# A change to a kernel

A Trainium2 kernel in raw Bass. Each change is traced through the code before it is run; then its result is given, and at the end why.

## The inputs

From the reference program:

~~~python
kernel_name = 'mk_decoder_postln_d1_seqx_r4_be1f2b'
~~~

The reference program's inputs, by name, type and shape:

~~~text
x: float32 [16, 128, 256]
ctx_1024: float32 [16, 128, 256]
L0_attn_Wq: float32 [256, 256]
L0_attn_bq: float32 [256]
L0_attn_Wk: float32 [256, 256]
L0_attn_bk: float32 [256]
L0_attn_Wv: float32 [256, 256]
L0_attn_bv: float32 [256]
L0_attn_Wo: float32 [256, 256]
L0_attn_bo: float32 [256]
L0_attn_ln_g: float32 [256]
L0_attn_ln_b: float32 [256]
L0_xattn_Wq: float32 [256, 256]
L0_xattn_bq: float32 [256]
L0_xattn_Wk: float32 [256, 256]
L0_xattn_bk: float32 [256]
L0_xattn_Wv: float32 [256, 256]
L0_xattn_bv: float32 [256]
L0_xattn_Wo: float32 [256, 256]
L0_xattn_bo: float32 [256]
L0_ffn_wg1: float32 [256, 64]
L0_ffn_bg1: float32 [64]
L0_ffn_wg2: float32 [64, 8]
L0_ffn_w_in: float32 [8, 256, 512]
L0_ffn_w_out: float32 [8, 512, 256]
~~~

## The kernel

This version passes the check below. Parts that the changes do not touch are left out, as marked.

~~~python
from contextlib import ExitStack
import numpy as np
import concourse.bass as bass
from concourse import mybir
f32 = mybir.dt.float32
f16 = mybir.dt.float16
bf16 = mybir.dt.bfloat16
ACT = mybir.ActivationFunctionType
ALU = mybir.AluOpType
AX = mybir.AxisListType
NB, S, D = 16, 128, 256
NH, DH = 16, 16
NE, HID, G = 8, 512, 64
P = 128
# ... lines 15 to 20 left out
EARLY = 10
HALVES = 2
TW = HALVES * P
MAXT = (2 * NB * S + NE * (TW - 1)) // TW
FULL = -(-(2 * S * EARLY - NE * (TW - 1)) // TW)
NX = 7
CAP = NB * S + TW
RW = D + 6
RB, RG, RI = D, D + 2, D + 4
# ... lines 30 to 35 left out
def decoder_layer(nc, x, ctx, wpack, rows, vecs, wg1, bg1, wg2, w_in, w_out, out):
    bkt = nc.dram_tensor("bkt", (NE * CAP + TW, RW), f32).ap()
    parts = nc.dram_tensor("parts", (SPARE + 2 * NB * S, D), f32).ap()
    es = ExitStack()
    with es:
        def sb(name, shape, dt=f32):
            return es.enter_context(nc.sbuf_tensor(name, shape, dt))
        def pair(name, shape, dt=f32):
            return [sb(f"{name}{i}", shape, dt) for i in range(2)]
        def sem(name):
            return es.enter_context(nc.semaphore(name))
# ... lines 47 to 58 left out
        weights = sb("weights", [P, 4096])
        wh = weights[:, 0:KC * NHL // 2].bitcast(f16).rearrange("p (k n) -> p k n", k=KC)
        wl = weights[:, KC * NHL // 2:KC * NHL].bitcast(f16).rearrange("p (k n) -> p k n", k=KC)
        wf = weights[:, KC * NHL:KC * (NHL + NFL)].rearrange("p (k n) -> p k n", k=KC)
        scratch = sb("scratch", [P, 4096])
        stage = scratch[:, 0:KC * NHL].rearrange("p (k n) -> p k n", k=KC)
        XC = pair("XC", [P, 2 * KC, P])
        XCTh = pair("XCTh", [P, 2 * KC, P], f16)
        XCTl = pair("XCTl", [P, 2 * KC, P], f16)
        XB = pair("XB", [P, D])
        QV = pair("QV", [P, 2 * D])
        qmax = pair("qmax", [P, NH])
        QS = pair("QS", [P, D])
        QE = pair("QE", [P, D])
        qsum = pair("qsum", [P, NH])
        qrec = pair("qrec", [P, NH])
        kmax = pair("kmax", [P, KC])
# ... lines 76 to 78 left out
        krec = pair("krec", [P, KC])
        QKT = pair("QKT", [P, 2 * KC, P])
        ST = pair("ST", [P, KC, P])
        OT = pair("OT", [P, KC, P])
# ... lines 83 to 86 left out
        R = pair("R", [P, 2, D])
        R1, R2 = ([r[:, k, :] for r in R] for k in range(2))
        X1 = pair("X1", [P, D])
        X1T = pair("X1T", [P, KC, P])
        K2 = pair("K2", [P, KC, P])
        V2 = pair("V2", [P, NH, 32])
# ... lines 93 to 100 left out
        NT = pair("NT", [P, 2, KC, P])
        O2T = [t[:, 0, :, :] for t in NT]
        REC = sb("REC", [P, NB, RW])
        X2T = pair("X2T", [P, KC, P])
        rows_all = sb("rows_all", [P, NB, D])
        EX = [rows_all[:, 8 * p:8 * p + 8, :].rearrange("q b d -> q (b d)")
              .rearrange("q (u j t) -> q u j t", u=4, j=4) for p in range(2)]
        TX = [rows_all[:].rearrange("p b d -> p (b d)")[:, HALVES * RW * k:HALVES * RW * (k + 1)]
              .rearrange("p (f w) -> p f w", f=HALVES) for k in range(NX)]
        XR = [scratch[:, EARLY * P + D * k:EARLY * P + D * (k + 1)] for k in range(3)] + [sb("XR3", [P, D])[:]]
# ... lines 111 to 115 left out
        GG = scratch[0:G, 0:EARLY * P].rearrange("g (b t) -> g b t", t=P)
# ... lines 117 to 122 left out
        second = sb("second", [P, NB])
        LG = sb("LG", [P, EARLY, NE])
        PLC = sb("PLC", [P, EARLY + 1, NE])
        lower = sb("lower", [P, NE, NE])
        along_i = sb("along_i", [P, 32], mybir.dt.int32)
        along = sb("along", [P, 32])
# ... lines 129 to 131 left out
        spare_i = sb("spare_i", [P, MAXT, HALVES], mybir.dt.int32)
        spare_f = sb("spare_f", [P, MAXT, HALVES])
        down8 = sb("down8", [P, NE])
# ... lines 135 to 140 stand in the diff
        selh = sb("selh", [P, NB + 1, NE], f16)
        over = sb("over", [P, NE, NE])
# ... lines 143 to 148 left out
        end = sb("end", [P, NE])
# ... lines 150 to 153 left out
        dest = sb("dest", [P, 2, NB], mybir.dt.int32)
        pad = sb("pad", [P, NE], mybir.dt.int32)
        spot = HALVES * RW * NX
        free = rows_all[:].rearrange("p b d -> p (b d)")[:, spot:]
# ... lines 158 to 163 stand in the diff
        texp = sb("texp", [P, MAXT], mybir.dt.int32)
        base = sb("base", [P, MAXT], mybir.dt.int32)
        mine = sb("mine", [P, HALVES, 2])
        picked = sb("picked", [P, 2, HALVES, 2])
# ... lines 168 to 170 left out
        EWF = [scratch[:, 2048 + 1024 * p:3072 + 1024 * p] for p in range(2)]
        TXh = [t[:].bitcast(f16).rearrange("p (c t) -> p c t", c=KC) for t in (QS[0], QS[1])]
        TXl = [t[:].bitcast(f16).rearrange("p (c t) -> p c t", c=KC) for t in (XB[0], XB[1])]
        HF = [scratch[:, 1024 * k:1024 * k + 1024].rearrange("p (h t) -> p h t", h=HC) for k in range(2)]
        HH = [t[:].bitcast(f16).rearrange("p (h t) -> p h t", h=HC) for t in QV]
        HL = [t[:].rearrange("p k d -> p (k d)").bitcast(f16).rearrange("p (h t) -> p h t", h=HC) for t in R]
        Y = [t[:].rearrange("p c t -> p (c t)").rearrange("p (f d) -> p f d", f=HALVES) for t in QKT]
# ... lines 178 to 182 left out
        bank = [es.enter_context(nc.psum_tensor(f"bank{i}", [P, 512], f32)) for i in range(8)]
# ... lines 184 to 190 left out
        s_prep = sem("s_prep")
# ... lines 192 to 209 left out
        s_nat, s_mx, s_mT_ps, s_mT = sem("s_nat"), sem("s_mx"), sem("s_mT_ps"), sem("s_mT")
        s_sc, s_ex, s_pv = sem("s_sc"), sem("s_ex"), sem("s_pv")
        s_ln, s_rec, s_nt, s_two, s_o2T = sem("s_ln"), sem("s_rec"), sem("s_nt"), sem("s_two"), sem("s_o2T")
        s_ao2, s_r2, s_x2, s_x2T, s_x2sb = sem("s_ao2"), sem("s_r2"), sem("s_x2"), sem("s_x2T"), sem("s_x2sb")
        s_gg, s_l_ps = sem("s_gg"), sem("s_l_ps")
        s_gh, s_gcp = sem("s_gh"), sem("s_gcp")
        s_ewld = [sem(f"s_ewld{q}") for q in range(2)]
        s_sel, s_cnt_ps, s_spare = sem("s_sel"), sem("s_cnt_ps"), sem("s_spare")
        s_lcp, s_pcp = sem("s_lcp"), sem("s_pcp")
# ... lines 219 to 225 stand in the diff
        s_yld = [sem(f"s_yld{g}") for g in range(NB // GT)]
        s_blank = sem("s_blank")
        s_ewh, s_ewl, s_up, s_hf = sem("s_ewh"), sem("s_ewl"), sem("s_up"), sem("s_hf")
        s_hh, s_hl, s_dn = sem("s_hh"), sem("s_hl"), sem("s_dn")
        s_put = [[sem(f"s_put{k}{f}") for f in range(HALVES)] for k in range(2)]
        s_fst, s_fve, s_frs = sem("s_fst"), sem("s_fve"), sem("s_frs")
        s_fy, s_outs = sem("s_fy"), sem("s_outs")
        s_fadd, s_fnm = sem("s_fadd"), sem("s_fnm")
# ... lines 234 to 240 stand in the diff
        def split3(pe, dst, a_h, a_l, b_h, b_l, n=KC):
            for c in range(n):
# ... lines 243 to 245 left out
        def one(word, emit):
            step, b = word.split(":")
            emit(step, int(b), int(b) % 2, int(b) // 2)
        def pipeline(head, order, emit, tail):
# ... lines 250 to 256 stand in the diff
            for word in tail.split():
                one(word, emit)
        block = es.enter_context(nc.Block())
        @block.sync
        def _(sp):
            sp.dma_start(vec[:], vecs).then_inc(s_vec_ld, 16)
            sp.dma_start(stage[:, :, 0:512], wpack[:, :, 0:512]).then_inc(s_w_ld[0], 16)
            def load(half, p):
                sp.dma_start(XC[p][:, 0:KC, :].rearrange("p k d -> p (k d)"), x_v[half, p]).then_inc(s_xld[p], 16)
                sp.dma_start(XC[p][:, KC:2 * KC, :].rearrange("p k d -> p (k d)"), ctx_v[half, p]).then_inc(s_cld[p], 16)
            load(0, 0)
            sp.dma_start(stage[:, :, CK:CK + D], wpack[:, :, CK:CK + D]).then_inc(s_w_ld[1], 16)
            sp.dma_start(rowb[:, RQV:RQV + 2 * D], rows[RQV:RQV + 2 * D].partition_broadcast(P)).then_inc(s_rows_ld, 16)
            load(0, 1)
# ... lines 271 to 279 left out
            def rows_of(first):
                return bkt[first, :].rearrange("(p f) w -> p f w", f=HALVES)
            blanks = blank[:].unsqueeze(1).to_broadcast([P, HALVES, RW])
            sp.wait_ge(s_blank, 4)
            sp.dma_start(rows_of(slice(NE * CAP, NE * CAP + TW)), blanks).then_inc(s_spare, 16)
            def emit(step, b, p, half):
                if step == "load" and past(b, 2):
                    sp.wait_ge(s_xcT, b - 1)
                    sp.wait_ge(s_xb, b - 1)
                    load(half, p)
                if step == "weights" and b >= 2:
                    if b >= 4:
                        sp.wait_ge(s_ewl, b - 3)
                    else:
                        sp.wait_ge(s_wsp_l, KC * 3)
# ... lines 295 to 301 stand in the diff
                first = sp.value_load(base[0:1, t:t + 1], min_val=0, max_val=NE * CAP)
                sp.dma_start(TX[t % NX], rows_of(bass.ds(first, TW))).then_inc(s_tld[t % NX], 16)
            sp.wait_ge(s_spare, 16)
            sp.wait_ge(s_pv, 4 * NB)
            sp.wait_ge(s_tables, 1)
            sp.wait_ge(s_scat[0], 16 * 2 * EARLY)
# ... lines 308 to 316 stand in the diff
            for t in range(FULL, MAXT):
                tile_load(t)
            for f in range(HALVES):
# ... lines 320 to 331 left out
        def _(pool):
# ... lines 333 to 339 left out
            for p in range(2):
                pool.memset(NM[p][:], 0.0).then_inc(s_cst, 1)
                pool.memset(V2[p][:], 0.0).then_inc(s_cst, 1)
# ... lines 343 to 363 left out
            pool.memset(blank[:, 0:RB], 0.0).then_inc(s_blank, 1)
            pool.memset(blank[:, RG:RW], 0.0).then_inc(s_blank, 1)
            pool.memset(blank[:, RB:RG], -1.0).then_inc(s_blank, 1)
            pool.iota(along_i[:], [[1, 32]], base=0, channel_multiplier=0).then_inc(s_cst, 1)
            pool.iota(ids_i[:], [[P, NB], [NB * S, 2]], base=SPARE, channel_multiplier=1).then_inc(s_cst, 1)
            pool.iota(spare_i[:], [[TW, MAXT], [P, HALVES]], base=0, channel_multiplier=1).then_inc(s_cst, 1)
# ... lines 370 to 377 left out
            def norm(n, p, b, src, dst, signal):
                power(n, p, b)
                pool.wait_ge(s_cstb, 6)
# ... lines 381 to 393 stand in the diff
                    if past(b, 2):
                        pool.wait_ge(s_qe, b - 1)
                    pool.tensor_tensor(QS[p][:].rearrange("p (h d) -> p h d", h=NH),
                                       QV[p][:, 0:D].rearrange("p (h d) -> p h d", h=NH),
                                       qmax[p][:].unsqueeze(2).to_broadcast([P, NH, DH]),
                                       ALU.subtract).then_inc(s_qs, 1)
                if step == "qn":
                    pool.wait_ge(s_qrec, b + 1)
                    pool.tensor_tensor(QE[p][:].rearrange("p (h d) -> p h d", h=NH),
                                       QE[p][:].rearrange("p (h d) -> p h d", h=NH),
                                       qrec[p][:].unsqueeze(2).to_broadcast([P, NH, DH]),
                                       ALU.mult).then_inc(s_qn, 1)
                if step == "xb":
# ... lines 407 to 410 left out
                    pool.tensor_tensor(XB[p][:], XC[p][:, 0:KC, :].rearrange("p k d -> p (k d)"), rowb[:, RO:RO + D], ALU.add)\
                        .then_inc(s_xb, 1)
                if step == "pw0":
# ... lines 414 to 416 left out
                if step == "n1":
# ... lines 418 to 420 left out
                    norm(1, p, b, R1[p], X1[p][:], s_x1)
                if step == "x1b":
# ... lines 423 to 428 left out
                    pool.tensor_tensor(XR[b % 4], X1[p][:], rowb[:, RO2:RO2 + D], ALU.add)\
                        .then_inc(s_x1b, 1)
                if step == "nr":
                    pool.wait_ge(s_cstb, 6)
                    pool.wait_ge(s_nt, b + 1)
                    pool.tensor_scalar(NT[p][:, 1, :, :], NT[p][:, 1, :, :], -1.0, 2.0, ALU.mult, ALU.add).then_inc(s_two, 1)
                    pool.wait_ge(s_two, b + 1)
                    pool.tensor_tensor(O2T[p], O2T[p], NT[p][:, 1, :, :], ALU.mult).then_inc(s_o2T, 1)
                if step == "pw2":
# ... lines 438 to 451 stand in the diff
                    pool.wait_ge(s_y, 2 * t + f + 1)
                    pool.nop(nofuse=True)
                    pool.indirect_dma_start(parts, bass.IndirectOffsetOnAxis(ap=home[:, t, f:f + 1], axis=0),
# ... lines 455 to 457 left out
            def sum_of_choices(g):
                rows = slice(GT * g, GT * g + GT)
                pool.wait_ge(s_yld[g], 32)
                pool.tensor_tensor(rows_all[:, rows, :], PT[0][:, rows, :], PT[1][:, rows, :], ALU.add).then_inc(s_fadd, 1)
# ... lines 462 to 468 left out
        def _(act):
            act.preload_act_table_set("natural_log_exp_and_others")
            def weights_high(q):
                cols = (slice(0, 512), slice(512, 768), slice(768, 1280))[q]
                act.wait_ge(s_w_ld[q], 16)
                act.activation(wh[:, :, cols], stage[:, :, cols], ACT.Copy, scale=PSCALE).then_inc(s_wsp_h, 1)
            weights_high(0)
            def gate_hidden(lo, hi):
                at = lo % EARLY
                act.wait_ge(s_gcp, hi)
                act.wait_ge(s_g_ld, 48)
                act.activation(GG[:, at:at + hi - lo, :], GG[:, at:at + hi - lo, :], ACT.Gelu,
                               bias=bg1_c[:], scale=2.0).then_inc(s_gg, 1)
            def copy(dst, src, signal, scale=1.0):
                act.activation(dst, src, ACT.Copy, scale=scale).then_inc(signal, 1)
            def emit(step, b, p, half):
# ... lines 485 to 518 left out
                if step == "OT":
# ... lines 520 to 522 left out
                    copy(OT[p][:], chunks(bank[B_O], KC), s_oT)
                if step == "X1T":
# ... lines 525 to 527 left out
                    copy(X1T[p][:], chunks(bank[B_X1], KC), s_x1sb)
                if step == "K2":
# ... lines 530 to 532 left out
                    for c in range(KC):
                        act.activation(K2[p][:, c, :], bank[B_KV][:, c * P:(c + 1) * P], ACT.Identity,
                                       bias=vec[:, VK2 + c:VK2 + c + 1], scale=1.0 / PSCALE).then_inc(s_k2, 1)
                if step == "V2":
# ... lines 537 to 539 left out
                    copy(V2[p][:].rearrange("p (i q) w -> p i (q w)", q=2).rearrange("p i (x d) -> p i x d", d=DH)[:, :, 0:4:3, :],
                         bank[B_KV][:, D:2 * D].rearrange("p (i q d) -> p i q d", q=2, d=DH), s_v2, 1.0 / PSCALE)
                if step == "QM0":
                    act.wait_ge(s_q2_ps, b + 1)
                    if past(b, 2):
                        act.wait_ge(s_sc, 4 * b - 4)
# ... lines 546 to 555 stand in the diff
                        act.wait_ge(s_sc, 4 * b - 4)
                    copy(MT[p][:], bank[B_MT][:, 0:P // 2].bitcast(bf16), s_mT)
# ... lines 558 to 564 left out
                if step == "lns":
                    act.wait_ge(s_pv, 4 * b + 4)
                    act.activation(LS[p][:], bank[B_PV][:, D:2 * D].rearrange("p (c t) -> p c t", c=KC), ACT.Ln).then_inc(s_ln, 1)
                if step == "rec":
                    act.wait_ge(s_ln, b + 1)
                    if past(b, 2):
                        act.wait_ge(s_nt, b - 1)
# ... lines 572 to 577 stand in the diff
                    act.activation(LE[:, rows, :], L[:, rows, :], ACT.Exp).then_inc(s_le, 1)
                if step == "second":
                    act.wait_ge(s_gap, b + 1)
                    rows = (slice(0, EARLY), slice(EARLY, NB))[b]
                    act.activation(second[:, rows], gap[:, rows], ACT.Exp).then_inc(s_second, 1)
                if step == "lcp":
                    act.wait_ge(s_l_ps, 1)
                    copy(LG[:].rearrange("p b e -> p (b e)"), LGP[0], s_lcp)
                if step == "pcp":
                    act.wait_ge(s_cnt_ps, 1)
                    copy(PLC[:].rearrange("p b e -> p (b e)"), PLP[0], s_pcp)
                if step == "X2T":
# ... lines 590 to 592 left out
                    copy(X2T[p][:], chunks(bank[B_X2], KC), s_x2sb)
                if step == "gcp":
                    act.wait_ge(s_gh, b + 1)
# ... lines 596 to 611 stand in the diff
                act.wait_ge(s_tT, t + 1)
                if t >= 2:
                    act.wait_ge(s_up, t - 1)
                copy(TXh[t % 2], chunks(bank[6 + t % 2], KC, TW), s_tTh)
            def hidden(t):
# ... lines 617 to 620 left out
                for g in range(2):
                    for dst, signal in ((HF, s_hf), (HH, s_hh)):
                        act.activation(dst[t % 2][:, 2 * g:2 * g + 2, :], chunks(bank[2 * (t % 2) + g], 2, TW),
# ... lines 624 to 632 left out
            for f in range(HALVES):
# ... lines 634 to 645 left out
        def _(dve):
            chain = [0]
            def small(op):
                chain[0] += 1
                op.then_inc(s_prep, 1)
                dve.wait_ge(s_prep, chain[0])
# ... lines 652 to 681 left out
            def stats(n, p, b, src):
# ... lines 683 to 690 left out
                dve.tensor_scalar(veps[n][p][:], mv[n][p][:, 1:2], grow, grow * EPS, ALU.mult, ALU.add).then_inc(s_ve[n], 1)
# ... lines 692 to 694 left out
            def choice(g, k):
                rows = groups[g]
                n = rows.stop - rows.start
                if g == 0:
                    dve.wait_ge(s_lcp, 1)
# ... lines 700 to 714 left out
                else:
                    dve.tensor_tensor(selh[:, rows, :], sel[:, 0, rows, :], sel[:, 1, rows, :], ALU.add).then_inc(s_sel, 1)
# ... lines 717 to 723 left out
            def second_gate(g):
                rows = groups[g]
                dve.wait_ge(s_second, g + 1)
                dve.tensor_tensor(REC[:, rows, RG + 1], second[:, rows], REC[:, rows, RG], ALU.mult).then_inc(s_rec_ok, 1)
            def destinations(g):
                rows = groups[g]
                n = rows.stop - rows.start
                if g == 0:
                    dve.wait_ge(s_pcp, 1)
# ... lines 733 to 736 left out
                small(dve.tensor_tensor(at_row[:, rows, :], place[:, 0:n, :], ecap[:].unsqueeze(1).to_broadcast([P, n, NE]), ALU.add))
                small(dve.tensor_tensor(spick[:, :, rows, :], sel[:, :, rows, :],
                                        at_row[:, rows, :].unsqueeze(1).to_broadcast([P, 2, n, NE]), ALU.mult))
                small(dve.tensor_reduce(dest_f[:, :, rows], spick[:, :, rows, :], AX.X, ALU.add))
                dve.tensor_copy(dest[:, :, rows], dest_f[:, :, rows]).then_inc(s_dest, 1)
                if g == 1:
                    small(dve.tensor_copy(total[:], place[:, n, :]))
                    dve.tensor_tensor(pad[:], total[:], ecap[:], ALU.add).then_inc(s_pad, 1)
            def over_steps(sizes, first, op):
                small(dve.tensor_tensor(over[:], sizes.unsqueeze(2).to_broadcast([P, NE, NE]),
                                        steps[:, first:first + NE].unsqueeze(1).to_broadcast([P, NE, NE]), op))
                small(dve.tensor_reduce(ntile[:], over[:], AX.X, ALU.add))
            def starts(first):
                small(dve.tensor_tensor(ahead[:], lower[:], ntile[:].unsqueeze(1).to_broadcast([P, NE, NE]), ALU.mult))
                small(dve.tensor_reduce(start[:], ahead[:], AX.X, ALU.add))
                if first:
# ... lines 753 to 772 stand in the diff
                over_steps(PLC[:, EARLY, :], 1, ALU.is_ge)
                starts(0)
                tables(0, FULL)
                small(dve.tensor_scalar(room[:], start[:], -1.0, float(FULL), ALU.mult, ALU.add))
                small(dve.tensor_scalar(room[:], room[:], 0.0, None, ALU.max))
                small(dve.tensor_tensor(used[:], room[:], ntile[:], ALU.min))
            def other_tiles():
                over_steps(total[:], 0, ALU.is_gt)
                small(dve.tensor_tensor(ntile[:], ntile[:], used[:], ALU.subtract))
                starts(FULL)
                tables(FULL, MAXT)
            def emit(step, b, p, half):
                first = isinstance(b, int) and b == 0
                if step == "XCTl":
                    dve.wait_ge(s_xcTh, b + 1)
                    dve.tensor_tensor(XCTl[p][:], chunks(bank[B_XC], 2 * KC), XCTh[p][:], ALU.subtract).then_inc(s_xcTl, 1)
# ... lines 789 to 796 left out
                if step == "qvsb":
# ... lines 798 to 803 left out
                    dve.scalar_tensor_tensor(QV[p][:], bank[B_QV][:, :], 1.0 / PSCALE, rowb[:, RQV:RQV + 2 * D],
                                             ALU.mult, ALU.add).then_inc(s_qv_sb, 1)
                if step == "kmax":
# ... lines 807 to 809 left out
                    dve.tensor_reduce(kmax[p][:], chunks(bank[B_KK], KC), AX.X, ALU.max).then_inc(s_km, 1)
                    dve.wait_ge(s_km, 2 * b + 1)
                    dve.scalar_tensor_tensor(kmax[p][:], kmax[p][:], 1.0 / PSCALE, vec[:, VK:VK + KC],
                                             ALU.mult, ALU.add).then_inc(s_km, 1)
# ... lines 814 to 816 left out
                    dve.tensor_tensor(knb[p][:], vec[:, VK:VK + KC], kmax[p][:], ALU.subtract).then_inc(s_knb, 1)
# ... lines 818 to 821 left out
                if step == "qsum":
                    dve.wait_ge(s_qe, b + 1)
                    dve.tensor_reduce(qsum[p][:], QE[p][:].rearrange("p (h d) -> p h d", h=NH), AX.X,
                                      ALU.add).then_inc(s_qsum, 1)
# ... lines 826 to 828 left out
                    dve.reciprocal(qrec[p][:], qsum[p][:]).then_inc(s_qrec, 1)
                if step == "krec":
                    dve.wait_ge(s_ke, 2 * b + 2)
                    dve.reciprocal(krec[p][:], ksum[p][:]).then_inc(s_krec, 1)
# ... lines 833 to 860 left out
                if step == "QM1":
# ... lines 862 to 864 left out
                    for q in range(2):
                        dve.tensor_scalar(QM[p][:, 1, q, :], bank[B_Q2B][:, 0:P], mask2[:, q:q + 1],
                                          bq2m[:, q, 1:2], ALU.mult, ALU.add).then_inc(s_qm1, 1)
                    if first:
                        constants()
                if step[:-1] == "mx":
# ... lines 871 to 874 left out
                    dve.tensor_reduce(NM[p][:, u, 0:4], chunks(bank[NAT_BANK[u]], 4), AX.X, ALU.max,
                                      negate=True).then_inc(s_mx, 1)
# ... lines 877 to 884 left out
                if step == "R2":
# ... lines 886 to 889 left out
                    dve.tensor_tensor(R2[p], bank[B_AO2][:, 0:D], XR[b % 4], ALU.add).then_inc(s_r2, 1)
                if step == "ewl" and b >= 2:
# ... lines 892 to 894 left out
                if step == "s2":
                    dve.wait_ge(s_r2, b + 1)
                    stats(2, p, b, R2[p])
                if step == "nr":
                    dve.wait_ge(s_nt, b + 1)
                    dve.tensor_scalar(NT[p][:, 1, :, :], NT[p][:, 1, :, :], -1.0, 2.0, ALU.mult, ALU.add).then_inc(s_two, 1)
                    dve.wait_ge(s_two, b + 1)
                    dve.tensor_tensor(O2T[p], O2T[p], NT[p][:, 1, :, :], ALU.mult).then_inc(s_o2T, 1)
                if step == "n2":
                    dve.wait_ge(s_rs[2], b + 1)
                    dve.wait_ge(s_x2, b)
                    dve.tensor_scalar(REC[:, b, 0:D], R2[p], mv[2][p][:, 0:1], rstd[2][p][:], ALU.subtract, ALU.mult).then_inc(s_x2, 1)
                if step in ("choice1", "choice2"):
                    choice(b, int(step[-1]) - 1)
                if step == "gate1":
                    first_gate(b)
                if step == "gate2":
                    second_gate(b)
                if step == "dest":
# ... lines 914 to 926 stand in the diff
                if t >= 2:
                    dve.wait_ge(s_up, t - 1)
                dve.tensor_tensor(TXl[t % 2], chunks(bank[6 + t % 2], KC, TW), TXh[t % 2], ALU.subtract).then_inc(s_tTl, 1)
# ... lines 930 to 938 left out
            def whose(t):
                rows = TX[t % NX]
                small(dve.tensor_scalar(mine[:], rows[:, :, RB:RB + 2], down_f[:, t:t + 1], None, ALU.is_equal))
                small(dve.tensor_tensor(picked[:], rows[:, :, RG:RG + 4].rearrange("p f (v k) -> p v f k", v=2),
                                        mine[:].unsqueeze(1).to_broadcast([P, 2, HALVES, 2]), ALU.mult))
                small(dve.tensor_reduce(gate[:, t, :, :], picked[:], AX.X, ALU.add))
                dve.tensor_tensor(home[:, t, :], gate[:, t, 1, :], spare_f[:, t, :], ALU.max).then_inc(s_home, 1)
            def gated(t):
                dve.wait_ge(s_dn, t + 1)
                for f in range(HALVES):
                    if t >= 2:
                        dve.wait_ge(s_put[t % 2][f], 16 * (t // 2))
                    dve.scalar_tensor_tensor(Y[t % 2][:, f, :], bank[4 + t % 2][:, f * D:(f + 1) * D],
                                             gate[:, t, 0, f:f + 1], TX[t % NX][:, f, 0:D],
                                             ALU.mult, ALU.add).then_inc(s_y, 1)
# ... lines 954 to 971 left out
            for g in range(NB // GT):
# ... lines 973 to 984 left out
                dve.tensor_scalar(fve[:, rows], fmv[:, rows, 1], EPS, None, ALU.add).then_inc(s_fve, 1)
# ... lines 986 to 989 left out
        def _(pe):
# ... lines 991 to 1001 left out
            def full(dst, a, b):
# ... lines 1003 to 1015 left out
            def gate_logits(lo, hi, signal):
                g = lo >= EARLY
                at = EARLY * g
                ps = LGP[g]
                for b in range(lo, hi):
                    last = pe.matmul(ps[:, (b - at) * NE:(b - at + 1) * NE], GG[:, b % EARLY, :], wg2_f[:],
                                     start=True, stop=True)
                if signal:
                    last.then_inc(s_l_ps, 1)
# ... lines 1025 to 1027 left out
            def counts(g):
                lo, hi = (0, EARLY, NB)[g], (0, EARLY, NB)[g + 1]
# ... lines 1030 to 1040 left out
            def emit(step, b, p, half):
# ... lines 1042 to 1053 left out
                if step == "qv":
# ... lines 1055 to 1064 left out
                    token_major(bank[B_QV][:, :], CQV, 2 * D, XCTh[p], XCTl[p]).then_inc(s_qv_ps, 1)
                if step == "kk":
# ... lines 1067 to 1073 left out
                    feature_major(bank[B_KK], CK, XCTh[p], XCTl[p]).then_inc(s_k_ps, 1)
# ... lines 1075 to 1085 left out
                if step == "mean":
                    pe.wait_ge(s_wo_fold, KC)
                    pe.wait_ge(s_bo_fold, 1)
                    full(bank[B_AO][:, D:2 * D], lambda c: mean[:], lambda c: wf[:, c, FO:FO + D]).then_inc(s_mean_ps, 1)
# ... lines 1090 to 1110 left out
                if step == "st":
# ... lines 1112 to 1120 left out
                if step == "oT":
# ... lines 1122 to 1134 left out
                if step == "ao":
                    if first:
                        pe.wait_ge(s_wo_mid, KC)
# ... lines 1138 to 1144 stand in the diff
                    full(bank[B_AO][:, 0:D], lambda c: OT[p][:, c, :], lambda c: wf[:, c, FO:FO + D]).then_inc(s_ao_ps, 1)
                if step == "x1T":
# ... lines 1147 to 1152 left out
                if step == "q2":
# ... lines 1154 to 1156 left out
                    if counted:
                        through(s_mx, 4, 4, b - 1)
# ... lines 1159 to 1162 left out
                    for f in range(KC):
                        last = full(bank[(B_Q2, B_Q2B)[f]][:, 0:P], lambda c: wf[:, c, FQ2 + f * P:FQ2 + (f + 1) * P],
                                    lambda c: X1T[p][:, c, :])
                    last.then_inc(s_q2_ps, 1)
                if step == "nat":
                    pe.wait_ge(s_k2, 2 * b + 2)
                    pe.wait_ge(s_qm0, 2 * b + 2)
                    pe.wait_ge(s_qm1, 2 * b + 2)
                    through(s_ke, 2, 2, b + 2)
# ... lines 1172 to 1179 stand in the diff
                        through(s_qkT, 1, 1, b + 1)
                        through(s_qv_sb, 1, 1, b + 2)
# ... lines 1182 to 1188 left out
                if step == "mT":
                    if first:
                        pe.wait_ge(s_cstb, 2)
                    pe.wait_ge(s_mx, 4 * b + 4)
                    through(s_mx, 4, 4, b)
# ... lines 1194 to 1198 left out
                if step == "sc":
# ... lines 1200 to 1216 left out
                    for c in range(KC):
                        for u in range(4):
                            last = pe.matmul(bank[SC_BANK[u]][:, 2 * c * P:2 * (c + 1) * P], K2[p][rows32(u), c, :],
# ... lines 1220 to 1222 left out
                                last.then_inc(s_sc, 1)
                if step == "pv":
# ... lines 1225 to 1230 stand in the diff
                    for c in range(KC):
                        for q in range(2):
                            for u in range(4):
                                pe.matmul(bank[B_PV][rows32(u), c * P:(c + 1) * P], V2[p][:, 8 * c + 2 * u + q, :],
# ... lines 1235 to 1241 left out
                if step == "ao2":
# ... lines 1243 to 1247 left out
                    full(bank[B_AO2][:, 0:D], lambda c: O2T[p][:, c, :], lambda c: wf[:, c, FO2:FO2 + D]).then_inc(s_ao2, 1)
                if step == "x2T":
                    pe.wait_ge(s_x2, b + 1)
                    through(s_qkT, 1, 1, b + 5)
                    if counted:
                        through(s_mx, 4, 1, b + 3)
# ... lines 1254 to 1256 left out
                    turn(bank[B_X2], lambda c: REC[:, b, c * P:(c + 1) * P], KC).then_inc(s_x2T, 1)
                if step == "gh":
# ... lines 1259 to 1261 left out
                    through(s_mx, 4, 3, b + 3)
                    if counted:
# ... lines 1264 to 1286 stand in the diff
                    pe.wait_ge(s_tTl, t - 1)
                for f in range(HALVES):
                    for c in range(KC):
                        last = pe.transpose(bank[6 + t % 2][:, c * TW + f * P:c * TW + (f + 1) * P],
                                            TX[t % NX][:, f, c * P:(c + 1) * P], ident[:])
                last.then_inc(s_tT, 1)
            def expert_of(t):
                if t == FULL:
                    pe.wait_ge(s_tables, 2)
                return pe.value_load(texp[0:1, t:t + 1], min_val=0, max_val=NE - 1)
            def up(t, e):
# ... lines 1298 to 1301 left out
                wi_h, wi_l = (EW_v[:, e, lo, 0, :].rearrange("p (k h) -> p k h", k=KC) for lo in range(2))
                for h in range(HC):
                    last = split3(pe, bank[2 * (t % 2) + h // 2][:, h % 2 * TW:(h % 2 + 1) * TW],
# ... lines 1305 to 1307 left out
            def down(t, e):
# ... lines 1309 to 1312 left out
                wo_h, wo_l = (EW_v[:, e, lo, 1, :].rearrange("p (k d) -> p k d", k=HC) for lo in range(2))
# ... lines 1314 to 1366 left out
~~~

## The check

Each version is built for the chip and then run in the instruction-level simulator with its race detector on. The run must end, and the outputs must be finite and agree with the reference within bounds. A version can fail by a data race, a semaphore race, a deadlock, NaN or inf, wrong values, a read of memory that it has not written, or a refusal by the build. The simulator fills memory that was never written with NaN and refuses most reads of bytes that still belong to an earlier tile.

## Change 1, to the kernel above

~~~diff
--- before.py
+++ after.py
@@ -135,6 +135,8 @@
         before = sb("before", [P, P], f16)
         ones = sb("ones", [P, P], f16)
         blank = sb("blank", [P, RW])
+        blank2 = scratch[:, 2048:2048 + HALVES * RW]
+        blank2_v = blank2.rearrange("p (f w) -> p f w", f=HALVES)
         rest = sb("rest", [P, NB, NE])
         score = sb("score", [P, NB, NE])
         sel = sb("sel", [P, 2, NB, NE])
@@ -158,6 +160,7 @@
         passed = free[:, 0:MAXT * (NE + 1)].rearrange("p (t e) -> p t e", e=NE + 1)
         gate = free[:, 208:208 + 4 * MAXT].rearrange("p (t v f) -> p t v f", v=2, f=HALVES)
         home = free[:, 304:304 + 2 * MAXT].bitcast(mybir.dt.int32).rearrange("p (t f) -> p t f", f=HALVES)
+        passed0 = sb("passed0", [P, FULL, NE + 1])
         texp_f = sb("texp_f", [P, MAXT])
         down_f = sb("down_f", [P, MAXT])
         base_f = sb("base_f", [P, MAXT])
@@ -219,7 +222,7 @@
         s_off, s_gap, s_le, s_second = sem("s_off"), sem("s_gap"), sem("s_le"), sem("s_second")
         s_rec_ok, s_dest, s_home = sem("s_rec_ok"), sem("s_dest"), sem("s_home")
         s_scat = [sem(f"s_scat{g}") for g in range(2)]
-        s_pad, s_padded = sem("s_pad"), sem("s_padded")
+        s_pad, s_padded, s_blank2 = sem("s_pad"), sem("s_padded"), sem("s_blank2")
         s_tld = [sem(f"s_tld{k}") for k in range(NX)]
         s_tT, s_tTh, s_tTl = sem("s_tT"), sem("s_tTh"), sem("s_tTl")
         s_y, s_tables = sem("s_y"), sem("s_tables")
@@ -234,7 +237,7 @@
         B_XC, B_QV, B_KK, B_QK, B_ST, B_O, B_S0, B_AO, B_X1, B_KV = 4, 0, 7, 0, 1, 3, 4, 6, 3, 2
         B_Q2, B_Q2B, B_MT, B_PV, B_AO2, B_X2, B_GH, B_BO2, B_FOLD = 5, 0, 5, 7, 1, 0, 6, 5, 6
         NAT_BANK, SC_BANK = (0, 7, 6, 5), (2, 1, 4, 3)
-        LGP = [bank[6][:, 256:256 + EARLY * NE], bank[5][:, 0:(NB - EARLY) * NE]]
+        LGP = [bank[7][:, 0:EARLY * NE], bank[5][:, 0:(NB - EARLY) * NE]]
         PLP = [bank[6][:, 256:256 + (EARLY + 1) * NE], bank[4][:, 0:(NB - EARLY + 1) * NE]]
         def past(row, back):
             return not isinstance(row, int) or row >= back
@@ -250,7 +253,7 @@
             steps = [(word[:-2], int(word[-1])) for word in order.split()]
             for word in head.split():
                 one(word, emit)
-            for i in range(3, NB + 1):
+            for i in range(3, NB - 1):
                 for step, lag in steps:
                     if 0 <= i - lag < NB + 2 * (step in ("weights", "ewh", "ewl")):
                         emit(step, i - lag, (i - lag) % 2, (i - lag) // 2)
@@ -295,7 +298,7 @@
                     sp.dma_start(EWF[p].rearrange("p (k n) -> p k n", k=(KC, HC)[p]), (w_in, w_out)[p][half - 1])\
                       .then_inc(s_ewld[p], 16)
             pipeline("load:2 weights:2",
-                     "load/0 weights/0", emit, "weights:17")
+                     "load/0 weights/0", emit, "load:15 weights:15 weights:16 weights:17")
             def tile_load(t):
                 if t >= NX:
                     sp.wait_ge(s_y, 2 * (t - NX) + 2)
@@ -308,9 +311,10 @@
             for t in range(FULL):
                 tile_load(t)
             sp.wait_ge(s_pad, 1)
+            sp.wait_ge(s_blank2, 3)
             for e in range(NE):
                 behind = sp.value_load(pad[0:1, e:e + 1], min_val=0, max_val=NE * CAP - TW)
-                sp.dma_start(rows_of(bass.ds(behind, TW)), blanks).then_inc(s_padded, 16)
+                sp.dma_start(rows_of(bass.ds(behind, TW)).rearrange("p f w -> p (f w)"), blank2).then_inc(s_padded, 16)
             sp.wait_ge(s_tables, 2)
             sp.wait_ge(s_scat[1], 16 * 2 * (NB - EARLY))
             sp.wait_ge(s_padded, 16 * NE)
@@ -381,13 +385,12 @@
                 pool.wait_ge(s_rs[n], b + 1)
                 pool.tensor_scalar(dst, src, mv[n][p][:, 0:1], rstd[n][p][:], ALU.subtract, ALU.mult).then_inc(signal, 1)
             def scatter(n):
-                for i in range(2 * n, 2 * n + 2):
-                    b, k = i // 2, i % 2
-                    pool.wait_ge(s_rec_ok, (b >= EARLY) + 1)
-                    pool.wait_ge(s_dest, (b >= EARLY) + 1)
-                    pool.nop(nofuse=True)
-                    pool.indirect_dma_start(bkt, bass.IndirectOffsetOnAxis(ap=dest[:, k, b:b + 1], axis=0), REC[:, b, :], None)\
-                        .then_inc(s_scat[b >= EARLY], 16)
+                b, k = n // 2, n % 2
+                pool.wait_ge(s_rec_ok, (b >= EARLY) + 1)
+                pool.wait_ge(s_dest, (b >= EARLY) + 1)
+                pool.nop(nofuse=True)
+                pool.indirect_dma_start(bkt, bass.IndirectOffsetOnAxis(ap=dest[:, k, b:b + 1], axis=0), REC[:, b, :], None)\
+                    .then_inc(s_scat[b >= EARLY], 16)
             def emit(step, b, p, half):
                 if step == "qs":
                     pool.wait_ge(s_qmax, b + 1)
@@ -438,14 +441,16 @@
                     power(2, p, b)
                 if step == "n2":
                     norm(2, p, b, R2[p], REC[:, b, 0:D], s_x2)
-                if step == "scatter":
+                if step == "sc":
                     scatter(b)
             pipeline("qs:0 xb:0 qn:0 qs:1 xb:1 qn:1 pw0:0 n1:0 qs:2 xb:2 x1b:0",
                      "pw0/2 qn/1 n1/2 xb/0 x1b/2 n2/5 nr/4 qs/0", emit,
-                     "pw0:15 n1:15 x1b:15 nr:13 n2:12 scatter:0 scatter:1 n2:13 scatter:2 scatter:3 scatter:4 scatter:5 pw2:14 "
-                     "scatter:6 scatter:7 pw2:15 scatter:8 scatter:9")
-            for b in range(EARLY, NB):
-                scatter(b)
+                     "pw0:13 qn:14 n1:13 xb:15 x1b:13 n2:10 nr:11 qs:15 "
+                     "pw0:14 qn:15 n1:14 x1b:14 n2:11 nr:12 "
+                     "sc:0 sc:1 pw0:15 sc:2 sc:3 n1:15 sc:4 x1b:15 sc:5 sc:6 pw2:12 sc:7 sc:8 sc:9 pw2:13 sc:10 sc:11 sc:12 sc:13 "
+                     "pw2:14 sc:14 sc:15 sc:16 sc:17 pw2:15 sc:18 sc:19")
+            for n in range(2 * EARLY, 2 * NB):
+                scatter(n)
             def put(t):
                 pool.wait_ge(s_home, t + 1)
                 for f in range(HALVES):
@@ -546,10 +551,6 @@
                     for q in range(2):
                         act.activation(QM[p][:, 0, q, :], bank[B_Q2][:, 0:P], ACT.Identity,
                                        bias=bq2m[:, q, 0:1], scale=mask2[:, q:q + 1]).then_inc(s_qm0, 1)
-                    if b == EARLY + 3:
-                        for g in range(3):
-                            emit("gelu", g, 0, 0)
-                        act.preload_act_table_set("natural_log_exp_and_others")
                 if step == "MTc":
                     act.wait_ge(s_mT_ps, b + 1)
                     if past(b, 2):
@@ -572,6 +573,8 @@
                     act.activation(RS[p][:], LS[p][:], ACT.Exp, scale=-1.0).then_inc(s_rec, 1)
                 if step == "gelu":
                     gate_hidden(*((0, 4), (4, 8), (8, 10), (10, 14), (14, 16))[b])
+                if step == "back":
+                    act.preload_act_table_set("natural_log_exp_and_others")
                 if step == "exps":
                     act.wait_ge(s_off, b + 1)
                     rows = (slice(0, EARLY), slice(EARLY, NB))[b]
@@ -596,16 +599,18 @@
                     if b >= EARLY:
                         act.wait_ge(s_l_ps, 1)
                     copy(GG[:, b % EARLY, :], bank[B_GH][0:G, 0:P], s_gcp)
-                    if b == EARLY:
-                        emit("lcp", 0, 0, 0)
                 if step == "ewh" and b >= 2:
                     act.wait_ge(s_ewld[p], 8 * b - 8 * p)
                     act.activation(EW_v[:, half - 1, 0, p, :], EWF[p], ACT.Copy, scale=WSCALE).then_inc(s_ewh, 1)
-            pipeline("XCTh:0 wh:1 XCTh:1 wh:2 qe:0 ke:0 gw:0 qkT:0 qe:1 ke:1 OT:0 K2:0 V2:0 XCTh:2 qkT:1 qe:2 ke:2 X1T:0 OT:1 ewh:2 QM0:0",
-                     "ex0/4 ex1/4 ex2/4 ex3/4 XCTh/0 qkT/1 X2T/6 K2/2 X1T/2 MTc/3 V2/2 lns/4 rec/4 ewh/0 "
+            pipeline("XCTh:0 wh:1 XCTh:1 wh:2 qe:0 ke:0 gw:0 qkT:0 qe:1 ke:1 OT:0 K2:0 V2:0 XCTh:2 qkT:1 qe:2 ke:2 X1T:0 OT:1 QM0:0",
+                     "ex0/4 ex1/4 ex2/4 ex3/4 XCTh/0 qkT/1 X2T/6 K2/2 X1T/2 MTc/3 V2/2 lns/4 rec/4 ewh/1 "
                           "gcp/6 OT/1 qe/0 ke/0 QM0/2", emit,
-                     "ex0:13 ex1:13 ex2:13 ex3:13 exps:0 X2T:11 K2:15 X1T:15 V2:15 lns:13 MTc:14 rec:13 QM0:15 gcp:11 second:0 pcp:0 "
-                     "ewh:17 ex0:14 ex1:14 ex2:14 ex3:14 lns:14 MTc:15 rec:14 X2T:12 ex0:15 ex1:15 ex2:15 ex3:15 X2T:13 gcp:12 "
+                     "ex0:11 ex1:11 ex2:11 ex3:11 XCTh:15 qkT:14 X2T:9 K2:13 X1T:13 MTc:12 V2:13 lns:11 rec:11 ewh:14 gcp:9 OT:14 "
+                     "qe:15 ke:15 QM0:13 gelu:0 gelu:1 gelu:2 back:0 lcp:0 "
+                     "ex0:12 ex1:12 ex2:12 ex3:12 exps:0 qkT:15 X2T:10 K2:14 X1T:14 MTc:13 V2:14 second:0 lns:12 rec:12 gcp:10 OT:15 "
+                     "pcp:0 QM0:14 ewh:15 "
+                     "ex0:13 ex1:13 ex2:13 ex3:13 X2T:11 K2:15 X1T:15 V2:15 lns:13 MTc:14 rec:13 QM0:15 gcp:11 ewh:16 "
+                     "ex0:14 ex1:14 ex2:14 ex3:14 lns:14 MTc:15 rec:14 X2T:12 ewh:17 ex0:15 ex1:15 ex2:15 ex3:15 X2T:13 gcp:12 "
                      "lns:15 rec:15 gcp:13 X2T:14 gelu:3 gcp:14 X2T:15 gcp:15 gelu:4 exps:1 second:1")
             act.preload_act_table(ACT.Gelu)
             def tile_high(t):
@@ -753,20 +758,21 @@
                     small(dve.tensor_scalar(start[:], start[:], float(first), None, ALU.add))
             def tables(lo, hi):
                 n = hi - lo
+                hit = passed[:, lo:hi, :] if lo else passed0[:]
                 small(dve.tensor_tensor(end[:], start[:], ntile[:], ALU.add))
-                small(dve.tensor_tensor(passed[:, lo:hi, 0:NE], end[:].unsqueeze(1).to_broadcast([P, n, NE]),
+                small(dve.tensor_tensor(hit[:, :, 0:NE], end[:].unsqueeze(1).to_broadcast([P, n, NE]),
                                         along[:, lo:hi].unsqueeze(2).to_broadcast([P, n, NE]), ALU.is_le))
-                small(dve.tensor_reduce(texp_f[:, lo:hi], passed[:, lo:hi, 0:NE], AX.X, ALU.add))
+                small(dve.tensor_reduce(texp_f[:, lo:hi], hit[:, :, 0:NE], AX.X, ALU.add))
                 small(dve.tensor_scalar(down_f[:, lo:hi], texp_f[:, lo:hi], -1.0, float(NE), ALU.mult, ALU.add))
                 small(dve.tensor_scalar(texp[:, lo:hi], texp_f[:, lo:hi], float(NE - 1), None, ALU.min))
                 small(dve.scalar_tensor_tensor(origin[:, 0:NE], start[:], -float(TW), ecap[:], ALU.mult, ALU.add))
                 if lo:
                     small(dve.scalar_tensor_tensor(origin[:, 0:NE], used[:], float(TW), origin[:, 0:NE], ALU.mult, ALU.add))
-                small(dve.tensor_tensor(passed[:, lo:hi, :], along[:, 0:NE + 1].unsqueeze(1).to_broadcast([P, n, NE + 1]),
+                small(dve.tensor_tensor(hit, along[:, 0:NE + 1].unsqueeze(1).to_broadcast([P, n, NE + 1]),
                                         texp_f[:, lo:hi].unsqueeze(2).to_broadcast([P, n, NE + 1]), ALU.is_equal))
-                small(dve.tensor_tensor(passed[:, lo:hi, :], passed[:, lo:hi, :],
+                small(dve.tensor_tensor(hit, hit,
                                         origin[:].unsqueeze(1).to_broadcast([P, n, NE + 1]), ALU.mult))
-                small(dve.tensor_reduce(base_f[:, lo:hi], passed[:, lo:hi, :], AX.X, ALU.add))
+                small(dve.tensor_reduce(base_f[:, lo:hi], hit, AX.X, ALU.add))
                 small(dve.tensor_tensor(base_f[:, lo:hi], base_f[:, lo:hi], steps[:, lo:hi], ALU.add))
                 dve.tensor_scalar(base[:, lo:hi], base_f[:, lo:hi], float(NE * CAP), None, ALU.min).then_inc(s_tables, 1)
             def full_tiles():
@@ -914,13 +920,21 @@
                     destinations(b)
                 if step == "full":
                     full_tiles()
+                if step == "blank":
+                    dve.memset(blank2_v[:, :, 0:RB], 0.0).then_inc(s_blank2, 1)
+                    dve.memset(blank2_v[:, :, RB:RG], -1.0).then_inc(s_blank2, 1)
+                    dve.memset(blank2_v[:, :, RG:RW], 0.0).then_inc(s_blank2, 1)
                 if step == "other":
                     other_tiles()
             pipeline("XCTl:0 wl:1 qvsb:0 qmax:0 kmax:0 bofold:0 XCTl:1 wl:2 qsum:0 krec:0 masks:0 qvsb:1 qmax:1 kmax:1 womid:0 STm:0 qsum:1 krec:1 s0:0 R1:0 s1:0 XCTl:2 STm:1 qvsb:2 qmax:2 kmax:2 qsum:2 krec:2 s0:1 R1:1 s1:1 QM1:0",
-                     "mx0/3 mx1/3 mx2/3 mx3/3 XCTl/0 R2/5 s2/5 ewl/1 STm/1 O2T/4 qvsb/0 qmax/0 s0/1 kmax/0 "
+                     "mx0/3 mx1/3 mx2/3 mx3/3 XCTl/0 R2/5 s2/5 ewl/2 STm/1 O2T/4 qvsb/0 qmax/0 s0/1 kmax/0 "
                           "QM1/2 R1/1 qsum/0 s1/1 krec/0", emit,
-                     "choice1:0 mx0:14 mx1:14 mx2:14 mx3:14 choice2:0 QM1:15 R2:12 O2T:13 s2:12 gate1:0 dest:0 gate2:0 mx0:15 mx1:15 "
-                     "mx2:15 mx3:15 ewl:16 R2:13 s2:13 O2T:14 nr:14 R2:14 s2:14 n2:14 ewl:17 O2T:15 nr:15 R2:15 s2:15 n2:15 full:0 "
+                     "mx0:12 mx1:12 mx2:12 mx3:12 XCTl:15 R2:10 s2:10 ewl:13 STm:14 O2T:11 qvsb:15 qmax:15 s0:14 kmax:15 QM1:13 R1:14 "
+                     "qsum:15 s1:14 krec:15 "
+                     "mx0:13 mx1:13 mx2:13 mx3:13 choice1:0 choice2:0 R2:11 s2:11 ewl:14 STm:15 O2T:12 gate1:0 s0:15 dest:0 gate2:0 "
+                     "QM1:14 R1:15 s1:15 "
+                     "mx0:14 mx1:14 mx2:14 mx3:14 QM1:15 R2:12 O2T:13 nr:13 s2:12 ewl:15 n2:12 mx0:15 mx1:15 mx2:15 mx3:15 "
+                     "R2:13 s2:13 O2T:14 nr:14 n2:13 full:0 R2:14 s2:14 ewl:16 n2:14 O2T:15 nr:15 R2:15 s2:15 n2:15 ewl:17 blank:0 "
                      "choice1:1 choice2:1 gate1:1 dest:1 gate2:1 other:0")
             def tile_low(t):
                 dve.wait_ge(s_tTh, t + 1)
@@ -1138,7 +1152,7 @@
                     pe.wait_ge(s_oT, b + 1)
                     through(s_gcp, 1, 1, b - 5)
                     if b - 5 == EARLY:
-                        pe.wait_ge(s_lcp, 1)
+                        pe.wait_ge(s_pcp, 1)
                     if counted:
                         through(s_mx, 4, 3, b - 2)
                         through(s_r1, 1, 1, b - 1)
@@ -1172,8 +1186,6 @@
                     through(s_r1, 1, 1, b + 1)
                     if counted:
                         through(s_gcp, 1, 1, b - 4)
-                        if b == NB - 1:
-                            pe.wait_ge(s_pcp, 1)
                         through(s_mT, 1, 1, b - 1)
                         through(s_mx, 4, 4, b - 1)
                         through(s_nt, 1, 1, b - 2)
@@ -1225,6 +1237,8 @@
                     pe.wait_ge(s_v2, b + 1)
                     pe.wait_ge(s_ex, 4 * b + 4)
                     through(s_mx, 4, 2, b + 1)
+                    if b == 12:
+                        pe.wait_ge(s_lcp, 1)
                     if counted:
                         through(s_ke, 2, 2, b + 3)
                         through(s_nt, 1, 1, b - 1)
@@ -1264,23 +1278,24 @@
                         through(s_gcp, 1, 1, b - 1)
                         through(s_r1, 1, 1, b + 4)
                     full(bank[B_GH][0:G, 0:P], lambda c: wg1_f[:, c, :], lambda c: X2T[p][:, c, :]).then_inc(s_gh, 1)
-                    if b == EARLY:
-                        pe.wait_ge(s_gg, 3)
-                        gate_logits(0, EARLY, True)
                 if step == "lg":
-                    pe.wait_ge(s_gg, 4 + b)
-                    gate_logits(*((10, 14, False), (14, 16, True))[b])
+                    if b == 0:
+                        pe.wait_ge(s_mx, 4 * 13 + 2)
+                    pe.wait_ge(s_gg, 3 + b)
+                    gate_logits(*((0, 10, True), (10, 14, False), (14, 16, True))[b])
                 if step == "cnt":
                     if b == 0:
-                        pe.wait_ge(s_gcp, EARLY + 2)
+                        pe.wait_ge(s_gcp, EARLY + 1)
                     counts(b)
                 if step == "cntpre":
                     counts_of_early()
             pipeline("xcT:0 qv:0 kk:0 bo:0 xcT:1 bo2:0 qv:1 kk:1 qk:0 mean:0 kv2:0 st:0 oT:0 ao:0 xcT:2 qk:1 st:1 qv:2 kk:2 x1T:0 oT:1 ao:1 q2:0 kv2:1 nat:0",
                      "xcT/0 qk/1 ao2/5 x1T/2 x2T/6 pv/4 mT/3 st/1 qv/0 gh/6 oT/1 kk/0 q2/2 ao/1 sc/3 nat/2 "
                          "kv2/1", emit,
-                     "x2T:11 x1T:15 pv:13 mT:14 q2:15 ao2:12 gh:11 cnt:0 sc:14 nat:15 ao2:13 pv:14 mT:15 x2T:12 sc:15 gh:12 "
-                     "ao2:14 x2T:13 pv:15 gh:13 x2T:14 ao2:15 gh:14 cntpre:0 lg:0 x2T:15 gh:15 lg:1 cnt:1")
+                     "xcT:15 qk:14 ao2:10 x1T:13 x2T:9 pv:11 mT:12 st:14 qv:15 gh:9 oT:14 kk:15 q2:13 ao:14 sc:12 nat:13 qk:15 lg:0 kv2:14 "
+                     "ao2:11 x1T:14 x2T:10 pv:12 mT:13 st:15 gh:10 oT:15 cnt:0 q2:14 ao:15 sc:13 nat:14 kv2:15 "
+                     "x2T:11 x1T:15 pv:13 mT:14 q2:15 ao2:12 gh:11 sc:14 nat:15 ao2:13 pv:14 mT:15 x2T:12 sc:15 gh:12 "
+                     "ao2:14 x2T:13 pv:15 gh:13 x2T:14 ao2:15 gh:14 cntpre:0 lg:1 x2T:15 gh:15 lg:2 cnt:1")
             def tile_turn(t):
                 pe.wait_ge(s_tld[t % NX], 16 * (t // NX + 1))
                 if t >= 2:
~~~

### Trace

1. Hunks in order.
- `blank2` views scratch columns 2048 to 2571.
- `passed0` is a new SBUF tensor [P, 3, 9].
- `s_blank2` is new.
- `LGP[0]` moves from bank 6 to bank 7, columns 0:80.
- The pipeline loop stops at i=14. The tails of sync, pool, act, dve and pe take over rows 15 and 16.
- Pad DMAs read `blank2` after `s_blank2` 3.
- `scatter(n)` handles one choice, interleaved as `sc`.
- Gelu, `back` and `lcp` move in the ACT order.
- `ewh` goes to lag 1 and `ewl` to lag 2.
- `tables` uses `hit`.
- The DVE takes nr:13 and n2:12, n2:13.
- PE gets lg:0 and earlier cnt:0, with waits on `s_lcp` and `s_pcp` moved and one on `s_mx` added.

2. Coverage. The loop gives i=3..14.
- Sync: load 3..14, then 15; weights to 14, then 15, 16, 17.
- Pool: pw0 to 12, then 13, 14, 15; qn to 13, then 14, 15; xb to 14, then 15; n2 to 9, then 10, 11; nr to 10, then 11, 12; pw2:12..15.
- DVE: R2 to 9, then 10..15; O2T to 10, then 11..15; mx to 11, then 12..15; nr 13..15; n2 12..15.
- ACT: ex to 10, then 11..15; gcp to 8, then 9..15; ewh to 13, then 14..17.
- PE: pv to 10, then 11..15; gh to 8, then 9..15; nat to 12, then 13..15.
- The `sc` words run 0..19, and the last loop runs 20..31. Each step appears once.

3. Bank 7. Its writers on PE run kk:15, nat:13 (u=1), lg:0, pv:12, after pv:11. Could lg:0 hit a reader? `pe.wait_ge(s_mx, 4 * 13 + 2)` is 54, reached when mx1:13 has read bank 7. The DVE reaches that after O2T:11 and kmax:15. ACT's lns:11 and ke:15 precede gelu:0..2, whose third increment lg:0 needs (`s_gg` 3). After lg:0, pv:12 is the next bank 7 writer, and it waits on `s_lcp`. The start flag clears bits only over a bank with nothing live in it.

4. Bank 6. cnt:0 writes columns 256:344 after gh:10. It waits `s_gcp` 11, so ACT's gcp:10 read is over. gh:10 itself waits through mx 13 and, if `counted`, r1 14. The following bank 6 writer is ao:15: `if b - 5 == EARLY: pe.wait_ge(s_pcp, 1)`. Between them only q2:14 runs, in banks 5 and 0. Later nat:14 and gh:11 lie behind ao:15, so the wait removed from nat:15 is covered.

5. Does the gelu/lg cycle deadlock? ACT before gelu:0 needs PE products up to q2:13 and oT:14; all precede lg:0. gcp:9 supplies count 10. lcp:0 then needs lg:0, which needs mx:13, which needs nat:13, issued earlier. kv2:14 and ao2:11 may wait on ex0:12 and ex1:12, and ACT reaches them right after lcp. The chain closes forwards.

6. Does cnt:0/dest:0 deadlock? ACT before pcp:0 runs exps:0 (needs choice:0, needs lcp), X2T:10, K2:14, V2:14, second:0, lns:12, rec:12, gcp:10, OT:15. PE supplies each before or at oT:15, all ahead of cnt:0. The DVE before dest:0 needs rec:12 for O2T:12 and s_le for gate1:0; both precede pcp. ao:15 waits for pcp, and R1:15 follows dest:0. No cycle.

7. Pool. Before sc:0 come n2:11 (needs s2:11) and nr:12 (needs O2T:12), both ahead of dest:0 on DVE. sc:0 needs gate2:0; pw0:15 needs s0:15, which DVE issues ahead of dest:0, and n1:15 needs s1:15, which DVE issues after gate2:0. n1:15 feeds x1T:15, QM1:15 and nat:15. DVE's n2:12 needs pw2:12, placed after sc:6; pool has no wait there on anything later than s2:12.

8. Is `s_two` raced when DVE takes nr:13? Pool's last is nr:12, waiting for 13. DVE issues nr:13 after R2:12, which needs ao2:12, which needs pool's o2T count 13. Pool's wait is therefore over. For `s_x2`, n2:12 on DVE has `dve.wait_ge(s_x2, b)`, 12, so pool's n2:11 is done.

9. Buffers p=0 after n2:12 moved: R2:14 and s2:14 follow n2:12 on DVE. The Trainium skill's TensorE page calls the VectorE queue strict FIFO. rstd[2][0] is rewritten by pw2:14, which needs s2:14's variance, later than n2:12. n2:13 against R2:15, s2:15 and pw2:15 is the same. The hidden waits of R2 are not needed for this order, since the `dve.wait_ge(s_x2, b)` of n2:13 and of n2:14 stand ahead of R2:14 and R2:15 and show n2:12 and n2:13 complete.

10. Weights. sp weights:b waits `s_ewl` b-3, meaning ewl:(b-2). weights:16 waits for ewl:14, which DVE does in row 16; ACT's ewh:16 is after gcp:11. weights:17 waits for ewl:15, which needs ewh:15; ewh:17 follows X2T:12, whose n2:12 follows ewl:15. For i=3, ewh:2 needs weights:2 and DVE's ewl:1 is skipped by `b >= 2`. It closes.

11. `blank2` overlaps EWF[0] (2048:3072). The last load there is weights:16, expert 7. ewh:16 reads it on ACT; ewl:16 subtracts after it (its wait is left out, but it needs EW_v's high half). `blank:0` stands after ewl:17. HF ends at 2047, GG at 1279, XR at 2047. The three memsets cover 0:256, 256:258 and 258:262 of both halves, all 524 columns. sp waits for 3. `rows_of` merged gives [128, 524], contiguous in DRAM, matching the source.

12. `passed0`. full:0 now runs before pv:15, while EX[1] still holds rows_all 2048:4095; `free` starts at 3668. FULL is ceil(520/256)=3, and lo=0 takes `passed0[:]`, so rows_all is untouched. `hit[:, :, 0:NE]` is written before the reduce reads it, and the whole is rewritten before the second. other:0 uses `passed` after n2:15, hence after pv:15. Growth is 108 bytes.

13. Early tables and loads: sp still waits `s_pv` 4*NB and `s_scat[0]` 320, and pool gives 20 scatters of 16. `lg` waits are 3, 4, 5 with ranges (0,10), (10,14), (14,16); `s_l_ps` reaches 1 then 2. gcp:10 overwrites GG slot 0 only after `s_l_ps` 1.

14. Weighing: no ordering, alias or count fault appears. The riskiest access is lg:0 in bank 7, closed by the `s_mx` 54 wait before and the `s_lcp` wait in pv:12; next is `blank2` over EWF[0], closed by ewl:16's wait for the load and ewh:16, by a later DVE wait such as n2:15's `dve.wait_ge(s_x2, b)` for ewl:16's own read, and by `s_blank2` for sp's reads. The forecast is a pass, with the left-out waits as residual risk.

Verdict before the run: it passes the check (chance of passing: 82 in 100).

### Result

The version passed the check. It also gave the right result on a Trainium2 chip.

## Why change 1 passed

A near version failed with a data race:

~~~text
RaceCondition: Single-core race (core 0)
WRITE(rows_all) without proper synchronization with prior op WRITE(rows_all) which is Activation instruction #355, but this WRITE is only synchronized with Activation instructions through #349.
Prior Instruction I-2591 : ACT Activation wait:S[s_pv]>=56 out=[dt.float32@rows_all_set+3584:[[4096, 128], [1, 512]]] in=[dt.float32@bank3_set:[[512, 128], [1, 512]], 0, 0.25, 0] func=ActivationFunctionType.Exp  update:S[s_ex]++1
[cut]
~~~

From that version to this one (the hunks that bear on the fault; 2 others are left out):

~~~diff
--- before.py
+++ after.py
@@ -758,8 +759,9 @@
             def tables(lo, hi):
                 n = hi - lo
+                hit = passed[:, lo:hi, :] if lo else passed0[:]
                 small(dve.tensor_tensor(end[:], start[:], ntile[:], ALU.add))
-                small(dve.tensor_tensor(passed[:, lo:hi, 0:NE], end[:].unsqueeze(1).to_broadcast([P, n, NE]),
+                small(dve.tensor_tensor(hit[:, :, 0:NE], end[:].unsqueeze(1).to_broadcast([P, n, NE]),
                                         along[:, lo:hi].unsqueeze(2).to_broadcast([P, n, NE]), ALU.is_le))
-                small(dve.tensor_reduce(texp_f[:, lo:hi], passed[:, lo:hi, 0:NE], AX.X, ALU.add))
+                small(dve.tensor_reduce(texp_f[:, lo:hi], hit[:, :, 0:NE], AX.X, ALU.add))
                 small(dve.tensor_scalar(down_f[:, lo:hi], texp_f[:, lo:hi], -1.0, float(NE), ALU.mult, ALU.add))
                 small(dve.tensor_scalar(texp[:, lo:hi], texp_f[:, lo:hi], float(NE - 1), None, ALU.min))
~~~

The easiest place to break is `full:0`. This change moves it from after `n2:15` to just after `n2:13`, while batch 15's softmax values may still be live.

`passed` starts at column 3668 of `rows_all` (2 × 262 × 7). `EX[1]` covers columns 2048 to 4095, and its u=3 quarter starts at 3584. With FULL = 3, the near version wrote 27 columns, 3668 to 3694, inside that quarter.

The near version's message names an Exp that writes 512 elements from 3584 after `s_pv` 56 = 4 × 14. That is likely `ex3:15`. The later write had been synchronized with ACT only through #349, and the Exp is #355. The message does not name the second writer; the first `passed[:, lo:hi, 0:NE]` write in `tables(0, FULL)` is likely.

`hit = passed[:, lo:hi, :] if lo else passed0[:]` gives the early call its own memory. The later call keeps `passed`, but `other:0` follows `R2:15`, which depends on batch 15's attention output. Before the change, `full:0` stood behind that same chain.

The deciding rule, from the message, is that two engines' writes to the same bytes need a synchronizing wait. The code supplies the overlap.

The trace in hindsight. The forecast was right, and step 12 decided it: 3668, the range of `EX[1]`, FULL = 3 and 108 bytes all recount.

Step 12 is false in "full:0 now runs before pv:15". `full:0` precedes `R2:14` on the DVE, but `pv:15` waits for nothing after `n2:13` there, so the printed lines leave the two unordered. That is why separate memory is needed.

Step 7's "pw0:15 needs s0:15" rests on left-out lines. Step 8's link from `ao2:12` to the `s_o2T` count, and step 10's `ewl` read after `ewh`, rest on them too. For the version as run, the result shows that no race or deadlock came of these points. Step 14 ranked bank 7 as the riskiest access; the near run shows that `passed0` was needed.

To carry over. When a step moves earlier in an engine's order, list every scratch view it writes, compute its columns in the shared tensor, and check each other engine's last access against the waits passed at the new position.
